# A change to a kernel

A Trainium2 kernel in raw Bass. Each change is traced through the code before it is run; then its result is given, and at the end why.

## The inputs

From the reference program:

~~~python
kernel_name = 'mk_macaron_d1_jaxref_r8_043eac'
_drawn_inputs = setup_inputs
def setup_inputs(seed: int=0):
    np.random.seed(seed)
    _w = jnp.asarray
    def _L0_attn_setup():
        import jax, jax.numpy as jnp
        import numpy as np
        from jax import lax
        N_EMBD = 128
        N_HEAD = 16
        HEAD_DIM = N_EMBD // N_HEAD
        EPS = 1e-06
        B, T = (4, 256)
        def _feature_map(x):
            return jax.nn.elu(x) + 1.0
        key = jax.random.key(seed)
        ks = jax.random.split(key, 5)
        scale = 1.0 / np.sqrt(N_EMBD)
        return {'x': jax.random.normal(ks[0], (B, T, N_EMBD), jnp.float32), 'W_attn': jax.random.normal(ks[1], (N_EMBD, 3 * N_EMBD), jnp.float32) * scale, 'b_attn': jax.random.normal(ks[2], (3 * N_EMBD,), jnp.float32) * 0.01, 'W_proj': jax.random.normal(ks[3], (N_EMBD, N_EMBD), jnp.float32) * scale, 'b_proj': jax.random.normal(ks[4], (N_EMBD,), jnp.float32) * 0.01}
    _L0_attn_in = _L0_attn_setup()
    def _L0_ffn_setup():
        import jax, jax.numpy as jnp
        import numpy as np
        B, S = (4, 64)
        H = 128
        I = 352
        E = 8
        K = 2
        IS = 176
        key = jax.random.key(seed)
        ks = jax.random.split(key, 8)
        def init(k, shape, fan_in):
            return (jax.random.normal(k, shape, jnp.float32) / np.sqrt(fan_in)).astype(jnp.float32)
        return {'hidden_states': jax.random.normal(ks[0], (B, S, H), jnp.float32), 'gate_w': init(ks[1], (H, E), H), 'Wg': init(ks[2], (E, H, I), H), 'Wu': init(ks[3], (E, H, I), H), 'Wd': init(ks[4], (E, I, H), I), 'Sg': init(ks[5], (H, IS), H), 'Su': init(ks[6], (H, IS), H), 'Sd': init(ks[7], (IS, H), IS)}
    _L0_ffn_in = _L0_ffn_setup()
    _d = {'L0_attn_x': _L0_attn_in['x'], 'L0_attn_W_attn': _L0_attn_in['W_attn'], 'L0_attn_b_attn': _L0_attn_in['b_attn'], 'L0_attn_W_proj': _L0_attn_in['W_proj'], 'L0_attn_b_proj': _L0_attn_in['b_proj'], 'L0_ffn_gate_w': _L0_ffn_in['gate_w'], 'L0_ffn_Wg': _L0_ffn_in['Wg'], 'L0_ffn_Wu': _L0_ffn_in['Wu'], 'L0_ffn_Wd': _L0_ffn_in['Wd'], 'L0_ffn_Sg': _L0_ffn_in['Sg'], 'L0_ffn_Su': _L0_ffn_in['Su'], 'L0_ffn_Sd': _L0_ffn_in['Sd']}
    _x0 = _d['L0_attn_x']
    _d['L0_attn_x'] = jax.random.normal(jax.random.fold_in(jax.random.key(seed), 1), (32, 256, 128), dtype=_x0.dtype)
    del _x0
    return _d
def setup_inputs(seed=0):
    import zlib
    import numpy as np
    out = dict(_drawn_inputs(seed))
    spreads = {}
    factors = {'L0_attn_b_attn': 3.526, 'L0_attn_b_proj': 3.795}
    for name, (base, spread) in spreads.items():
        noise = np.random.default_rng([zlib.crc32(name.encode()), seed]).standard_normal(out[name].shape)
        drawn = base * np.exp(spread * noise) if base else spread * noise
        out[name] = jnp.asarray(drawn.astype(out[name].dtype))
    for name, factor in factors.items():
        out[name] = (out[name] * factor).astype(out[name].dtype)
    return out
~~~

## The kernel

This version passes the check below. Parts that the changes do not touch are left out, as marked.

~~~python
from contextlib import ExitStack
import concourse.bass as bass
from concourse import mybir
F32, F16, I32, U32 = mybir.dt.float32, mybir.dt.float16, mybir.dt.int32, mybir.dt.uint32
ALU = mybir.AluOpType
ACT = mybir.ActivationFunctionType
AX = mybir.AxisListType
P = 128
D = 128
E = 8
K = 2
FI = 352
FS = 176
B, S = 32, 256
T = B * S
TILE = P
NJ = 4
GT = NJ * TILE
NG = T // GT
HEADS, HD = 16, 8
BLK = 256
HALVES = BLK // P
NBLK = T * K // BLK + E
NC = 3
FP = NC * P
SC = 2
UNITS = SC * 2
SW = FS // SC
REGION = T + BLK
ROWS = E * REGION + E * BLK
WORDS = 130
NOTOK = float(1 << 20)
SX, SWT, SH, SY, SBIAS = 10, 8, 2, 4, 10
EPS_LN, EPS_DEN = 1e-5, 1e-6
VD = HD + 1
KVW = HEADS * HD * VD
PHASES = 5
def macaron(nc, x, w_attn, b_attn, w_proj, b_proj, gate_w, wg, wu, wd, sg, su, sd, out):
    ctx = ExitStack()
    with ctx:
        def sb(name, shape, dt=F32):
            return ctx.enter_context(nc.sbuf_tensor(name, shape, dt))
        def ps(name, shape, dt=F32):
            return ctx.enter_context(nc.psum_tensor(name, shape, dt))
        def sem(name):
            return ctx.enter_context(nc.semaphore(name))
        routed = nc.dram_tensor("routed_rows", (ROWS, WORDS), F32).ap()
        result = nc.dram_tensor("expert_results", (K * T, D), F32).ap()
        X = sb("X", [P, T // P * D])
        PR = sb("PR", [P, NG * NJ * K])
        WG = sb("WG", [P, 2, E * FP], F16)
        WU = sb("WU", [P, 2, E * FP], F16)
        WD = sb("WD", [P, 2, E * NC * D], F16)
        GW = sb("GW", [P, 2, E], F16)
        SGW = sb("SGW", [P, 2, FS], F16)
        SUW = sb("SUW", [P, 2, FS], F16)
        SDW = sb("SDW", [P, 2, SC * D], F16)
        AW = sb("AW", [P, 2, 3 * D], F16)
        PW = sb("PW", [P, 2, D], F16)
        WSIZE = E * NC * D
# ... lines 61 to 76 left out
        before = sb("before", [P, P], F16)
# ... lines 78 to 129 left out
        Y = [reused("p (k j d) -> p k j d", k=K, j=NJ, d=D) for u in range(2)]
# ... lines 131 to 145 left out
        PSUM = ps("PSUM", [P, 8 * 512])
        def bank(n, m=1):
            return PSUM[:, 512 * n:512 * (n + m)]
        PT = bank(0).bitcast(F16)
        PL = bank(1)
        PG = [bank(2), bank(3)]
        PO = bank(4)
        KV0 = (3 * 512 - KVW) // 2
        PKV = bank(5, 3)[:, KV0:KV0 + KVW]
        PE_T = bank(7).bitcast(F16)
        PE_Y = bank(6)
# ... lines 157 to 160 left out
        s_xn, s_hi, s_lo, s_pt, s_xT = sem("s_xn"), sem("s_hi"), sem("s_lo"), sem("s_pt"), sem("s_xT")
        s_lg, s_chosen, s_pos, s_route = sem("s_lg"), sem("s_chosen"), sem("s_pos"), sem("s_route")
        s_vtop, s_th = sem("s_vtop"), sem("s_th")
        s_sgu, s_ssil, s_sh32, s_shhi, s_sh, s_so, s_sdone = (
            sem("s_sgu"), sem("s_ssil"), sem("s_sh32"), sem("s_shhi"), sem("s_sh"), sem("s_so"), sem("s_sdone"))
        s_scat = [sem("s_scat0"), sem("s_scat1")]
        s_base, s_pad, s_tab = sem("s_base"), sem("s_pad"), sem("s_tab")
# ... lines 168 to 173 left out
        s_Y = [sem("s_Y0"), sem("s_Y1")]
        s_comb, s_weighed, s_dev = sem("s_comb"), sem("s_weighed"), sem("s_dev")
        s_axn, s_ahi, s_alo, s_at, s_aT = sem("s_axn"), sem("s_ahi"), sem("s_alo"), sem("s_at"), sem("s_aT")
        s_qkv, s_qkvb, s_phi, s_kv, s_cum, s_cumu = (
            sem("s_qkv"), sem("s_qkvb"), sem("s_phi"), sem("s_kv"), sem("s_cum"), sem("s_cumu"))
        s_y32, s_yhi, s_ylo, s_yt, s_yT, s_ao, s_adone = (
            sem("s_y32"), sem("s_yhi"), sem("s_ylo"), sem("s_yt"), sem("s_yT"), sem("s_ao"), sem("s_adone"))
        s_out = sem("s_out")
        def wait(eng, s, v):
            if not isinstance(v, int) or v > 0:
                eng.wait_ge(s, v)
        def phase_end(eng, n):
            eng.drain().then_inc(s_phase, 1)
            eng.wait_ge(s_phase, PHASES * n)
        def pairs(eng, first, last, step):
            step(first, 0)
            step(first + 1, 1)
            with eng.Fori(0, (last - first) // 2 - 2) as i:
                step(i * 2 + (first + 2), 0)
                step(i * 2 + (first + 3), 1)
            step(last - 2, 0)
            step(last - 1, 1)
        def streams_of(eng, step):
            step(-2, 0, False, False, True)
            step(-1, 1, False, True, True)
            step(0, 0, True, True, True)
            with eng.Fori(0, (NG - 4) // 2) as i:
                step(i * 2 + 1, 1, True, True, True)
                step(i * 2 + 2, 0, True, True, True)
            step(NG - 3, 1, True, True, True)
            step(NG - 2, 0, True, True, False)
            step(NG - 1, 1, True, False, False)
        def SLOT(n, u):
            first = f_state[0] == 0
            return u if first else 0
        def cols(n, width, at=0, size=None):
            return bass.ds(n * width + at, width if size is None else size)
        def X3(n):
            return X[:, cols(n, GT)].rearrange("p (j d) -> p j d", j=NJ)
        block = ctx.enter_context(nc.Block())
        @block.sync
        def _(sp):
            def tokens(ap, g):
                return ap[g * GT:(g + 1) * GT, :].rearrange("(j p) d -> p j d", p=P)
            sp.dma_start(X3(0), tokens(x, 0)).then_inc(s_x0, 16)
            sp.dma_start(X3(1), tokens(x, 1)).then_inc(s_x0, 16)
            o = 0
            for w, n in ((gate_w, E), (sg, FS), (su, FS), (w_attn, 3 * D), (w_proj, D)):
                sp.dma_start(small_w[:, o:o + n], w).then_inc(s_load0, 16)
                o += n
            for c in range(SC):
                sp.dma_start(small_w[0:SW, o:o + D], sd[c * SW:(c + 1) * SW, :]).then_inc(s_load0, 16)
                o += D
# ... lines 227 to 248 left out
                def step(n, u):
                    m = n - f * NBLK
                    wait(sp, s_eT, n - 1)
                    wait(sp, s_placed, n - 1)
                    at = sp.value_load(row_i[0:1, bass.ds(m, 1)], min_val=0, max_val=ROWS - BLK)
                    sp.dma_start(xe[u][:, :, :], routed[bass.ds(at, BLK), :].rearrange("(h p) w -> p h w", p=P)
                                 ).then_inc(s_xe[u], 16)
                return step
            def load_results(n, u):
                wait(sp, s_comb, n - 1)
                for k in range(K):
                    g = n % NG if isinstance(n, int) else n - n_off[0]
                    sp.dma_start(Y[u][:, k, :, :],
                                 result[bass.ds(g * GT + k * T, GT), :].rearrange("(j p) d -> p j d", p=P)
                                 ).then_inc(s_Y[u], 16)
# ... lines 264 to 276 left out
            def store(n, u):
                g = n - NG
                sp.wait_ge(s_comb, n + 1)
                sp.dma_start(out[bass.ds(g * GT, GT), :].rearrange("(j p) d -> p j d", p=P), X3(g)).then_inc(s_out, 16)
            load_results(NG, 0)
# ... lines 282 to 290 left out
        def _(pool):
# ... lines 292 to 313 left out
            pool.iota(expert_no[:, :, :], [[0, NJ], [1, E]], base=0, channel_multiplier=0,
                      allow_small_or_imprecise_dtypes=True)
            pool.iota(block_no[:, :], [[1, NBLK]], base=0, channel_multiplier=0,
                      allow_small_or_imprecise_dtypes=True)
            pool.iota(region0[:, :], [[REGION, E]], base=0, channel_multiplier=0,
                      allow_small_or_imprecise_dtypes=True)
            for u in range(2):
                pool.iota(row[u][:, :, WORDS - 2], [[TILE, NJ]], base=u * GT, channel_multiplier=1,
                          allow_small_or_imprecise_dtypes=True)
            pool.drain().then_inc(s_const2, 1)
            def scatter(n, u):
                pool.wait_ge(s_route, n + 1)
                pool.tensor_tensor(dstc[:, :, :], dstf[u][:, :, :],
                                   ones32[:, 0:K * NJ].rearrange("p (k j) -> p k j", k=K), ALU.mult)
                pool.drain()
                pool.tensor_copy(idx[u][:, :, :], dstc[:, :, :])
                pool.drain()
                for k in range(K):
                    for j in range(NJ):
                        pool.indirect_dma_start(routed, bass.IndirectOffsetOnAxis(ap=idx[u][:, k, j:j + 1], axis=0),
                                                row[u][:, j, :], None).then_inc(s_scat[u], 16)
            def results(n, u):
                pool.wait_ge(s_eyb, n + 1)
                pool.tensor_tensor(carrier[:, u:u + 1], ones32[:, 0:1], ones32[:, 0:1], ALU.mult).then_inc(s_carrier, 1)
                for h in range(HALVES):
                    pool.indirect_dma_start(result, bass.IndirectOffsetOnAxis(ap=eidx[u][:, h:h + 1], axis=0),
                                            ey[u][:, h, :], None, bounds_check=K * T - 1, oob_is_err=False
                                            ).then_inc(s_res[u], 16)
            def low(n, dst, slot, high, s_high, s_low):
                pool.wait_ge(s_high, n + 1)
                pool.tensor_tensor(dst, xn[:, slot, :, :], high, ALU.subtract).then_inc(s_low, 1)
            def outer(m, q, a):
                pool.wait_ge(s_phi, m * 2 + (q + 1))
                k4 = qk[:, q, a, D:2 * D].rearrange("p (h i j) -> p h i j", h=HEADS, j=1).to_broadcast([P, HEADS, HD, VD])
                v4 = val[:, q, a, :, :].rearrange("p h (i j) -> p h i j", i=1).to_broadcast([P, HEADS, HD, VD])
                pool.tensor_tensor(kv[:, q, a, :].rearrange("p (h i j) -> p h i j", h=HEADS, i=HD), k4, v4, ALU.mult
                                   ).then_inc(s_kv, 1)
            def combine(g, u):
                pool.wait_ge(s_weighed, g + 1)
                for k in range(K):
                    pool.tensor_tensor(X3(g), X3(g), Y[u][:, k, :, :], ALU.add)
                    last = pool.drain()
                last.then_inc(s_comb, 1)
            def row_low(n, u):
                low(n, row[u][:, :, D // 2:D].bitcast(F16), SLOT(n, u), row[u][:, :, 0:D // 2].bitcast(F16), s_hi, s_lo)
            f_now = [0]
            for f in range(2):
                f_now[0] = f_state[0] = f
                if f == 0:
                    pairs(pool, 0, NG, scatter)
                else:
                    def step(m, u, route, attend, ready):
                        if attend:
                            outer(m + 1, 1, 0)
                        if route:
                            row_low(m + NG, u)
                        if attend:
                            outer(m + 1, 1, 1)
                        if ready:
                            low(m + 2, xa[:, 1, :, :], 1, xa[:, 0, :, :], s_ahi, s_alo)
                            if not (isinstance(m, int) and m == NG - 3):
                                combine(m + 3, 1 - u)
                            outer(m + 2, 0, 0)
                            outer(m + 2, 0, 1)
                        if route:
                            scatter(m + NG, u)
                    for q in range(2):
                        pool.memset(val[:, q, :, :, HD:VD], 1.0)
                    combine(0, 0)
                    streams_of(pool, step)
                for u in range(2):
                    pool.wait_ge(s_scat[u], 16 * K * NJ * NG // 2 * (f + 1))
                phase_end(pool, 2 * f + 1)
                pairs(pool, f * NBLK, (f + 1) * NBLK, results)
                for u in range(2):
                    pool.wait_ge(s_res[u], 16 * HALVES * NBLK // 2 * (f + 1))
                phase_end(pool, 2 * f + 2)
        @block.scalar
        def _(act):
            def part(dst, src):
                act.activation(dst, src, ACT.Copy, scale=float(2 ** SWT))
            act.wait_ge(s_load0, 16 * 11)
            act.wait_ge(s_wprep, 1)
            o = 0
            for w, n in ((GW, E), (SGW, FS), (SUW, FS), (AW, 3 * D), (PW, D)):
                part(w[:, 0, :], small_w[:, o:o + n])
                o += n
            part(SDW[0:SW, 0, :], small_w[0:SW, o:o + SC * D])
            act.activation(bias[:, :], bias_f[:, :], ACT.Copy, scale=2.0 ** SBIAS)
            act.drain().then_inc(s_whi, 1)
            def expert_weights(n):
                act.wait_ge(s_wload[n], 16 if n < 2 else 16 * NC)
                if n < 2:
                    W = (WG, WU)[n]
                    part(W[:, 0, :].rearrange("p (e i) -> p e i", e=E)[:, :, 0:FI],
                         expert_w[n][:, 0:E * FI].rearrange("p (e i) -> p e i", e=E))
                else:
                    v, w = (a.rearrange("p (e c h) -> p e c h", e=E, c=NC) for a in (expert_w[2][:, :], WD[:, 0, :]))
                    part(w[:, :, 0:NC - 1, :], v[:, :, 0:NC - 1, :])
                    part(w[0:FI - 2 * P, :, NC - 1, :], v[0:FI - 2 * P, :, NC - 1, :])
                act.drain().then_inc(s_whi, 1)
# ... lines 415 to 420 left out
            def norm(n, u, g):
                act.wait_ge(s_dev, n - u + 2 if f_state[0] == 0 else g + (NG + 3))
                normalize(SLOT(n, u), g)
            def high(n, u):
                wait(act, s_scat[u], (n - u) * (16 * K * NJ // 2))
                act.activation(row[u][:, :, 0:D // 2].bitcast(F16), xn[:, SLOT(n, u), :, :], ACT.Copy).then_inc(s_hi, 1)
            def evacuate(n, u):
                act.wait_ge(s_pt, n + 1)
                act.activation(xT[u][:, :, :], PT[:, :].rearrange("p (a t) -> p a t", a=2), ACT.Copy).then_inc(s_xT, 1)
            def shared_silu(n, c, h):
                act.wait_ge(s_sgu, n * UNITS + (c * 2 + h + 1))
                act.activation(ssil[:, c, h * GT // 2:(h + 1) * GT // 2], PG[h][0:SW, 0:GT // 2], ACT.Silu,
                               scale=2.0 ** -(SX + SWT)).then_inc(s_ssil, 1)
            def shared_high(n):
                act.wait_ge(s_sh32, n * UNITS + UNITS)
                wait(act, s_so, n)
                act.activation(shT[:, 0, :, :], sh32[:, :, :], ACT.Copy).then_inc(s_shhi, 1)
            def tanh(n):
                act.wait_ge(s_vtop, n + 1)
                act.activation(th[:, :], margin[:, :], ACT.Tanh, scale=0.5 * 2.0 ** -(SX + SWT)).then_inc(s_th, 1)
            def norm_high(m):
                act.wait_ge(s_dev, m + (NG + 1))
                normalize(1, m)
                act.activation(xa[:, 0, :, :], xn[:, 1, :, :], ACT.Copy).then_inc(s_ahi, 1)
            def norm_evacuate(m):
                act.wait_ge(s_at, m + 1)
                act.activation(xaT[:, :, :], PT[:, :].rearrange("p (a t) -> p a t", a=2), ACT.Copy).then_inc(s_aT, 1)
            def features(m, q, a):
                act.wait_ge(s_qkv, m * NJ + (2 * q + a + 1))
                z = PG[a]
                act.activation(relu[:, q, a, :], z[:, 0:2 * D], ACT.Relu, scale=2.0 ** -(SX + SWT))
                act.activation(expo[:, q, a, :], z[:, 0:2 * D], ACT.Exp, scale=2.0 ** -(SX + SWT))
                act.activation(val[:, q, a, :, 0:HD], z[:, 2 * D:3 * D].rearrange("p (h j) -> p h j", h=HEADS), ACT.Copy,
                               scale=2.0 ** -(SX + SWT)).then_inc(s_qkvb, 1)
            def weigh(g, u):
                act.wait_ge(s_Y[u], (g - u) * (16 * K // 2) + 16 * K)
                for k in range(K):
                    for j in range(NJ):
                        last = act.activation(Y[u][:, k, j, :], Y[u][:, k, j, :], ACT.Copy,
                                              scale=PR[:, cols(g, NJ * K, j * K + k, 1)])
                last.then_inc(s_weighed, 1)
            def y_high(m):
                act.wait_ge(s_y32, m + 1)
                act.activation(ya[:, 0, :, :], y32[:, :, :], ACT.Copy, scale=float(2 ** SY)).then_inc(s_yhi, 1)
            def y_evacuate(m):
                act.wait_ge(s_yt, m + 1)
                act.activation(yaT[:, :, :], PT[:, :].rearrange("p (a t) -> p a t", a=2), ACT.Copy).then_inc(s_yT, 1)
            def silu(n, u):
                act.wait_ge(s_egu, n + 1)
                act.activation(esil[u][:, :], PSUM[:, 1536 * u:1536 * u + 768], ACT.Silu,
                               scale=2.0 ** -(SX + SWT)).then_inc(s_esil, 1)
            def hi(n, u):
                act.wait_ge(s_eh32, n + 1)
                act.activation(ehT[u][:, 0, :, :], eh32[u][:, :].rearrange("p (c t) -> p c t", c=NC), ACT.Copy
                               ).then_inc(s_ehi, 1)
# ... lines 476 to 482 left out
            def res_value(n, u):
                return (n - u) * (16 * HALVES // 2)
            def experts(f):
                n0, n1 = f * NBLK, (f + 1) * NBLK
                def step(n, u):
                    silu(n, u)
                    hi(n - 1, 1 - u)
                    results(n - 2, u)
                silu(n0, 0)
                silu(n0 + 1, 1)
                hi(n0, 0)
                step(n0 + 2, 0)
                step(n0 + 3, 1)
                with act.Fori(0, (NBLK - 4) // 2) as i:
                    step(i * 2 + (n0 + 4), 0)
                    step(i * 2 + (n0 + 5), 1)
                hi(n1 - 1, 1)
                results(n1 - 2, 0)
                results(n1 - 1, 1)
            def first_ffn(n, u):
                edge = isinstance(n, int)
                ahead = not (edge and n == NG - 1)
                if ahead:
                    norm(n + 1, 1 - u, n + 1)
                for h in range(2):
                    shared_silu(n, 0, h)
                tanh(n)
                if ahead:
                    high(n + 1, 1 - u)
                for h in range(2):
                    shared_silu(n, 1, h)
                if ahead:
                    evacuate(n + 1, 1 - u)
                shared_high(n)
                if edge and n < 2:
                    expert_weights(n)
                if edge and n == NG - 2:
                    expert_weights(2)
            def streams(m, u, route, attend, ready):
                n = m + NG
                if route:
                    norm(n, u, m)
                    high(n, u)
                if ready:
                    norm_high(m + 2)
                if route:
                    evacuate(n, u)
                if ready:
                    norm_evacuate(m + 2)
                    if not (isinstance(m, int) and m == NG - 3):
                        weigh(m + 3, 1 - u)
                    for q in range(2):
                        for a in range(2):
                            features(m + 2, q, a)
                if attend:
                    y_high(m + 1)
                if route:
                    tanh(n)
                    for h in range(2):
                        shared_silu(n, 0, h)
                if attend:
                    y_evacuate(m + 1)
                if route:
                    for h in range(2):
                        shared_silu(n, 1, h)
                    shared_high(n)
            f_state[0] = 0
            norm(0, 0, 0)
            high(0, 0)
            evacuate(0, 0)
            pairs(act, 0, NG, first_ffn)
            phase_end(act, 1)
            experts(0)
            phase_end(act, 2)
            f_state[0] = 1
            weigh(0, 0)
            streams_of(act, streams)
            phase_end(act, 3)
            experts(1)
            phase_end(act, 4)
        @block.tensor
        def _(pe):
            def product(dst, a, b, start=True, stop=True):
                pe.matmul(dst, a[0], b[0], start=start, stop=False)
                pe.matmul(dst, a[0], b[1], start=False, stop=False)
                return pe.matmul(dst, a[1], b[0], start=False, stop=stop)
            def transpose_group(src, s):
                for part in range(2):
# ... lines 571 to 573 left out
            def transposes(n, u, m=None):
                pe.wait_ge(s_lo, n + 1)
                if m is None:
                    wait(pe, s_xT, n)
                else:
                    pe.wait_ge(s_yT, m + 1)
                transpose_group(lambda part, j: row[u][:, j, part * D // 2:(part + 1) * D // 2].bitcast(F16), s_pt)
            def logits(n, u):
                pe.wait_ge(s_xT, n + 1)
                for j in range(NJ):
                    t = slice(j * P, (j + 1) * P)
                    for a, b in ((0, 0), (0, 1), (1, 0), (1, 1)):
                        mm = pe.matmul(PL[:, j * E:(j + 1) * E], xT[u][:, a, t], GW[:, b, :], start=(a + b == 0), stop=(a + b == 2))
                mm.then_inc(s_lg, 1)
            def gate_up(n, u, c, h, last=False):
                i = c * 2 + h
                if c == 1 or f_state[0] == 0 or last:
                    wait(pe, s_sh32, n * UNITS + (i - 1))
                w = slice(c * SW, (c + 1) * SW)
                t = slice(h * GT // 2, (h + 1) * GT // 2)
                xh = [xT[u][:, a, t] for a in range(2)]
                product(PG[h][0:SW, 0:GT // 2], [SGW[:, 0, w], SGW[:, 1, w]], xh)
                product(PG[h][0:SW, GT // 2:GT], [SUW[:, 0, w], SUW[:, 1, w]], xh).then_inc(s_sgu, 1)
            def positions(n):
                pe.wait_ge(s_chosen, n + 1)
                pos = PL[:, 64:64 + (NJ + 1) * E]
                ch = chosen[:, :, :].rearrange("p j e -> p (j e)")
                pe.matmul(pos[:, 0:NJ * E], before[:, :], ch, start=True, stop=False, skip_group_check=True)
                for d in range(1, NJ + 1):
                    mm = pe.matmul(pos[:, d * E:(NJ + 1) * E], ones16[:, :], ch[:, 0:(NJ + 1 - d) * E], start=False,
                                   stop=(d == NJ), skip_group_check=True)
                mm.then_inc(s_pos, 1)
            def down(n, m=None):
                pe.wait_ge(s_sh, n + 1)
                if m is None:
                    wait(pe, s_sdone, n)
                else:
                    pe.wait_ge(s_adone, m + 1)
                for j in range(NJ):
                    t = slice(j * P, (j + 1) * P)
                    for c in range(SC):
                        h = slice(c * D, (c + 1) * D)
                        mm = product(PO[:, j * D:(j + 1) * D], [shT[:, 0, c, t], shT[:, 1, c, t]],
                                     [SDW[0:SW, 0, h], SDW[0:SW, 1, h]], start=(c == 0), stop=(c == SC - 1))
                mm.then_inc(s_so, 1)
            def attention_transposes(m):
                pe.wait_ge(s_alo, m + 1)
                if not isinstance(m, int) or m > 1:
                    pe.wait_ge(s_xT, m + (NG - 1))
                transpose_group(lambda part, j: xa[:, part, j, :], s_at)
            def qkv_products(m, q, a):
                j = 2 * q + a
                if q == 0:
                    pe.wait_ge(s_aT, m + 1)
                    if not isinstance(m, int) or m > 2:
                        pe.wait_ge(s_sh32, (m + (NG - 2)) * UNITS)
                    else:
                        wait(pe, s_qkvb, m * NJ)
                else:
                    pe.wait_ge(s_qkvb, m * NJ + (a + 1))
                t = slice(j * P, (j + 1) * P)
                pe.matmul(PG[a][:, 0:3 * D], rows_a[:, :], bias[:, 0:3 * D], start=True, stop=False)
                product(PG[a][:, 0:3 * D], [xaT[:, 0, t], xaT[:, 1, t]], [AW[:, 0, :], AW[:, 1, :]], start=False
                        ).then_inc(s_qkv, 1)
            def running_sums(m, q, a):
                j = 2 * q + a
                pe.wait_ge(s_kv, m * NJ + (j + 1))
                wait(pe, s_cumu, m * NJ + j)
                for lo, hi in ((0, 512 - KV0), (512 - KV0, 1024 - KV0), (1024 - KV0, KVW)):
                    mm = pe.matmul(PKV[:, lo:hi], upto[:, :], kv[:, q, a, lo:hi], start=True, stop=(a == 0))
                    if a:
                        mm = pe.matmul(PKV[:, lo:hi], ones32[:, :], kv[:, q, 0, lo:hi], start=False, stop=True)
                mm.then_inc(s_cum, 1)
            def y_transposes(m, ready):
                pe.wait_ge(s_ylo, m + 1)
                if ready:
                    pe.wait_ge(s_aT, m + 2)
                transpose_group(lambda part, j: ya[:, part, j, :], s_yt)
            def project(m):
                pe.wait_ge(s_yT, m + 1)
                if not isinstance(m, int) or m > 1:
                    pe.wait_ge(s_sdone, m + (NG - 1))
                for j in range(NJ):
                    t = slice(j * P, (j + 1) * P)
                    pe.matmul(PO[:, j * D:(j + 1) * D], rows_p[:, :], bias[:, 3 * D:4 * D], start=True, stop=False)
                    mm = product(PO[:, j * D:(j + 1) * D], [yaT[:, 0, t], yaT[:, 1, t]], [PW[:, 0, :], PW[:, 1, :]],
                                 start=False)
                mm.then_inc(s_ao, 1)
            def block_transposes(n, u):
# ... lines 663 to 693 left out
            def experts(f):
                n0, n1 = f * NBLK, (f + 1) * NBLK
                def step(n, u, e, e_down=None, ahead=True):
                    if ahead:
                        block_transposes(n + 1, 1 - u)
                    block_gate_up(n, u, e)
                    if e_down is not None:
                        block_down(n - 2, u, e_down)
                e = experts_of(0, 2)
                block_transposes(n0, 0)
                step(n0, 0, e[0])
                step(n0 + 1, 1, e[1])
                with pe.Fori(0, (NBLK - 4) // 4) as i:
                    e = experts_of(i * 4, 6)
                    for b in range(4):
                        step(i * 4 + (n0 + 2 + b), b % 2, e[b + 2], e[b])
                e = experts_of(NBLK - 4, 4)
                step(n1 - 2, 0, e[2], e[0])
                step(n1 - 1, 1, e[3], e[1], ahead=False)
                block_down(n1 - 2, 0, e[2])
                block_down(n1 - 1, 1, e[3])
            pe.wait_ge(s_const2, 1)
            pe.wait_ge(s_wprep, 2)
            def first_ffn(n, u):
                positions(n)
                if not isinstance(n, int) or n > 0:
                    down(n - 1)
                for h in range(2):
                    gate_up(n, u, 1, h)
                if not isinstance(n, int) or n < NG - 1:
                    transposes(n + 1, 1 - u)
                    logits(n + 1, 1 - u)
                    for h in range(2):
                        gate_up(n + 1, 1 - u, 0, h)
            def streams(m, u, route, attend, ready):
                n = m + NG
                if attend:
                    running_sums(m + 1, 0, 1)
                    running_sums(m + 1, 1, 0)
                if route:
                    transposes(n, u, m)
                if ready:
                    attention_transposes(m + 2)
                if route:
                    logits(n, u)
                if attend:
                    running_sums(m + 1, 1, 1)
                if route:
                    positions(n)
                if ready:
                    for q in range(2):
                        for a in range(2):
                            qkv_products(m + 2, q, a)
                if route:
                    if ready:
                        pe.wait_ge(s_qkvb, (m + 2) * NJ + NJ)
                    for h in range(2):
                        gate_up(n, u, 0, h, last=not ready)
                if attend:
                    y_transposes(m + 1, ready)
                if route:
                    for h in range(2):
                        gate_up(n, u, 1, h)
                if attend:
                    project(m + 1)
                if ready:
                    running_sums(m + 2, 0, 0)
                if route:
                    down(n, m + 1 if attend else m)
            f_state[0] = 0
            transposes(0, 0)
            logits(0, 0)
            for h in range(2):
                gate_up(0, 0, 0, h)
            pairs(pe, 0, NG, first_ffn)
            down(NG - 1)
            phase_end(pe, 1)
            experts(0)
            phase_end(pe, 2)
            f_state[0] = 1
            streams_of(pe, streams)
            phase_end(pe, 3)
            experts(1)
            phase_end(pe, 4)
        @block.vector
        def _(dve):
            def low(dst, src, high, scale):
                return dve.scalar_tensor_tensor(out=dst, in0=src, scalar=float(2 ** scale), in1=high,
                                                op0=ALU.mult, op1=ALU.subtract)
            def e3(ap, n):
                return ap.rearrange("p (e i) -> p e i", e=E)[:, :, 0:n]
# ... lines 785 to 790 left out
            for w, n in ((GW, E), (SGW, FS), (SUW, FS), (AW, 3 * D), (PW, D)):
                low(w[:, 1, :], small_w[:, o:o + n], w[:, 0, :], SWT)
                o += n
            low(SDW[0:SW, 1, :], small_w[0:SW, o:o + SC * D], SDW[0:SW, 0, :], SWT)
            low(bias_l[:, :], bias_f[:, :], bias[:, :], SBIAS)
            dve.drain()
# ... lines 797 to 801 left out
            def expert_weights(n):
                dve.wait_ge(s_whi, n + 2)
                if n < 2:
                    W = (WG, WU)[n]
                    low(e3(W[:, 1, :], FI), expert_w[n][:, 0:E * FI].rearrange("p (e i) -> p e i", e=E), e3(W[:, 0, :], FI), SWT)
                else:
                    v, h, l = (a.rearrange("p (e c h) -> p e c h", e=E, c=NC) for a in (expert_w[2][:, :], WD[:, 0, :], WD[:, 1, :]))
                    low(l[:, :, 0:NC - 1, :], v[:, :, 0:NC - 1, :], h[:, :, 0:NC - 1, :], SWT)
                    q = FI - 2 * P
                    low(l[0:q, :, NC - 1, :], v[0:q, :, NC - 1, :], h[0:q, :, NC - 1, :], SWT)
            def moments(slot, g):
                xs = X3(g)
                for j in range(NJ):
                    dve.bn_stats(stats[:, slot, j, :], xs[:, j, :])
                dve.drain()
                for j in range(NJ):
                    dve.bn_aggr(mv[:, slot, j, :], stats[:, slot, j, :])
            def deviations(count):
                v, y, a = var[:, :, :], rstd[:, :, :], newton[:, :, :]
                dve.drain()
                dve.tensor_scalar(v, mv[:, :, :, 1], EPS_LN, 2.0 ** (-2 * SX), ALU.add, ALU.mult)
                dve.drain()
                dve.tensor_single_scalar(a.bitcast(I32), v.bitcast(I32), 1, ALU.arith_shift_right)
                dve.drain()
                dve.tensor_scalar(y.bitcast(I32), a.bitcast(I32), -1.0, float(0x5f3759df), ALU.mult, ALU.add)
                dve.drain()
                for _ in range(3):
                    dve.tensor_tensor(a, y, y, ALU.mult)
                    dve.drain()
                    dve.scalar_tensor_tensor(out=a, in0=a, scalar=-0.5, in1=v, op0=ALU.mult, op1=ALU.mult)
                    dve.drain()
                    dve.scalar_tensor_tensor(out=y, in0=a, scalar=1.5, in1=y, op0=ALU.add, op1=ALU.mult)
                    dve.drain()
                dve.scalar_tensor_tensor(out=shift[:, :, :], in0=mv[:, :, :, 0], scalar=-1.0, in1=y, op0=ALU.mult,
                                         op1=ALU.mult).then_inc(s_dev, count)
            def choose(n, u, g):
# ... lines 838 to 855 left out
                dve.tensor_tensor(chosen[:, :, :], pick[:, 0, :, :], pick[:, 1, :, :], ALU.add).then_inc(s_chosen, 1)
            def place(n, u, g):
                dve.wait_ge(s_pos, n + 1)
                pos = PL[:, 64:64 + (NJ + 1) * E].rearrange("p (j e) -> p j e", j=NJ + 1)
                bj = base[:, :].rearrange("p (j e) -> p j e", j=1).to_broadcast([P, NJ, E])
                dve.tensor_tensor(posb[:, :, :], pos[:, 0:NJ, :], bj, ALU.add)
                dve.drain()
                dve.tensor_tensor(base[:, :], base[:, :], pos[:, NJ, :], ALU.add)
                pb = posb[:, :, :].rearrange("p (k j) e -> p k j e", k=1).to_broadcast([P, K, NJ, E])
                dve.tensor_tensor(pk[:, :, :, :], pick[:, :, :, :], pb, ALU.mult)
                dve.drain()
                dve.tensor_reduce(dstf[u][:, :, :], pk[:, :, :, :], AX.X, ALU.add).then_inc(s_route, 1)
            def probabilities(n, g):
                dve.wait_ge(s_th, n + 1)
                pr = PR[:, cols(g, NJ * K)].rearrange("p (j k) -> p j k", k=K)
                for k in range(K):
                    dve.tensor_scalar(pr[:, :, k], th[:, :], 0.5 - k, 0.5, ALU.mult, ALU.add)
            def shared(n, c, h):
                dve.wait_ge(s_ssil, n * UNITS + (c * 2 + h + 1))
                t = slice(h * GT // 2, (h + 1) * GT // 2)
                dve.scalar_tensor_tensor(out=sh32[:, c, t], in0=PG[h][0:SW, GT // 2:GT], scalar=2.0 ** (SH - SX - SWT),
                                         in1=ssil[:, c, t], op0=ALU.mult, op1=ALU.mult).then_inc(s_sh32, 1)
            def shared_low(n):
                dve.wait_ge(s_shhi, n + 1)
                low(shT[:, 1, :, :], sh32[:, :, :], shT[:, 0, :, :], 0).then_inc(s_sh, 1)
            def shared_add(n, g):
                dve.wait_ge(s_so, n + 1)
                xg = X[:, cols(g, GT)]
                dve.scalar_tensor_tensor(out=xg, in0=PO[:, :], scalar=0.5 * 2.0 ** -(SH + SWT), in1=xg,
                                         op0=ALU.mult, op1=ALU.add).then_inc(s_sdone, 1)
            def tables(f):
                dve.drain()
# ... lines 888 to 940 left out
            def experts(f):
                n0, n1 = f * NBLK, (f + 1) * NBLK
                def step(n, u, ahead=True):
                    if ahead:
                        block_in(n + 1, 1 - u, n + 1 - n0)
                    block_low(n - 1, 1 - u)
                    block_mult(n, u)
                block_in(n0, 0, 0)
                block_in(n0 + 1, 1, 1)
                block_mult(n0, 0)
                block_in(n0 + 2, 0, 2)
                block_low(n0, 0)
                block_mult(n0 + 1, 1)
                with dve.Fori(0, (NBLK - 4) // 2) as i:
                    step(i * 2 + (n0 + 2), 0)
                    step(i * 2 + (n0 + 3), 1)
                step(n1 - 2, 0)
                step(n1 - 1, 1, ahead=False)
                block_low(n1 - 1, 1)
            def combine(n, u, g):
                dve.wait_ge(s_Y[u], (n - u) * (16 * K // 2) + 16 * K)
                xs = X3(g)
                for k in range(K):
                    for j in range(NJ):
                        dve.scalar_tensor_tensor(out=xs[:, j, :], in0=Y[u][:, k, j, :],
                                                 scalar=PR[:, cols(g, NJ * K, j * K + k, 1)], in1=xs[:, j, :],
                                                 op0=ALU.mult, op1=ALU.add)
                    if k == 0:
                        dve.drain()
                dve.drain().then_inc(s_comb, 1)
            def features(m, q):
                dve.wait_ge(s_qkvb, m * NJ + (2 * q + 2))
                dve.scalar_tensor_tensor(out=qk[:, q, :, :], in0=expo[:, q, :, :], scalar=1.0, in1=relu[:, q, :, :],
                                         op0=ALU.min, op1=ALU.add).then_inc(s_phi, 1)
            def attend(m, q, a):
                j = 2 * q + a
                dve.wait_ge(s_cum, m * NJ + (j + 1))
                q4 = qk[:, q, a, 0:D].rearrange("p (h i j) -> p h i j", h=HEADS, j=1).to_broadcast([P, HEADS, HD, VD])
                dve.tensor_tensor(prod[:, a, :].rearrange("p (h i j) -> p h i j", h=HEADS, i=HD),
                                  PKV[:, :].rearrange("p (h i j) -> p h i j", h=HEADS, i=HD), q4, ALU.mult).then_inc(s_cumu, 1)
                dve.drain()
                dve.tensor_reduce(num[:, j, :, :], prod[:, a, :].rearrange("p (h i j) -> p h j i", h=HEADS, i=HD),
                                  AX.X, ALU.add)
            def divide(m):
                dve.drain()
                dve.tensor_scalar(rden[:, :, :], num[:, :, :, HD], EPS_DEN, None, ALU.add)
                dve.drain()
                dve.reciprocal(rden[:, :, :], rden[:, :, :])
                dve.drain()
                dve.tensor_tensor(y32[:, :, :].rearrange("p j (h i) -> p j h i", h=HEADS), num[:, :, :, 0:HD],
                                  rden[:, :, :].rearrange("p j (h i) -> p j h i", i=1).to_broadcast([P, NJ, HEADS, HD]),
                                  ALU.mult).then_inc(s_y32, 1)
            def y_low(m):
                dve.wait_ge(s_yhi, m + 1)
                low(ya[:, 1, :, :], y32[:, :, :], ya[:, 0, :, :], SY).then_inc(s_ylo, 1)
            def attention_add(m):
                dve.wait_ge(s_ao, m + 1)
                xg = X[:, cols(m, GT)]
                dve.scalar_tensor_tensor(out=xg, in0=PO[:, :], scalar=2.0 ** -(SY + SWT), in1=xg, op0=ALU.mult,
                                         op1=ALU.add).then_inc(s_adone, 1)
                dve.drain()
# ... lines 1002 to 1007 left out
            def first_ffn(n, u):
                edge = isinstance(n, int)
                ahead = not (edge and n == NG - 1)
                choose(n, u, n)
                if not (edge and n == 0):
                    shared_low(n - 1)
                place(n, u, n)
                for h in range(2):
                    shared(n, 0, h)
                probabilities(n, n)
                if ahead:
                    row_low(n + 1, 1 - u)
                for h in range(2):
                    shared(n, 1, h)
                if not (edge and n == 0):
                    shared_add(n - 1, n - 1)
                if u == 0 and not (edge and n == NG - 2):
                    if edge and n == 0:
                        dve.wait_ge(s_x1, 16 * (NG - 2))
                    moments(0, n + 2)
                    moments(1, n + 3)
                    deviations(2)
                if edge and n < 2:
                    expert_weights(n)
                if edge and n == NG - 2:
                    expert_weights(2)
            f_state[0] = 0
            moments(0, 0)
            moments(1, 1)
            deviations(2)
            row_low(0, 0)
            pairs(dve, 0, NG, first_ffn)
            shared_low(NG - 1)
            shared_add(NG - 1, NG - 1)
            tables(0)
            phase_end(dve, 1)
            experts(0)
            phase_end(dve, 2)
            def streams(m, u, route, attending, ready):
                n = m + NG
                if route:
                    moments(0, m)
                if ready:
                    dve.wait_ge(s_comb, m + 3)
                    moments(1, m + 2)
                deviations(1)
                if attending:
                    attend(m + 1, 0, 1)
                    attend(m + 1, 1, 0)
                if route:
                    choose(n, u, m)
                if attending:
                    attend(m + 1, 1, 1)
                    divide(m + 1)
                if ready:
                    features(m + 2, 0)
                    features(m + 2, 1)
                if route:
                    place(n, u, m)
                    probabilities(n, m)
                if attending:
                    y_low(m + 1)
                if route:
                    for c in range(SC):
                        for h in range(2):
                            shared(n, c, h)
                if attending:
                    attention_add(m + 1)
                if route:
                    shared_low(n)
                if ready:
                    attend(m + 2, 0, 0)
                if route:
                    shared_add(n, m)
            f_state[0] = 1
            for u in range(2):
                dve.tensor_scalar(row[u][:, :, WORDS - 2], row[u][:, :, WORDS - 2], float(-T), None, ALU.add)
            streams_of(dve, streams)
            tables(1)
            phase_end(dve, 3)
            experts(1)
            phase_end(dve, 4)
            pairs(dve, NG, 2 * NG, lambda n, u: combine(n, u, n - NG))
_INS = ['L0_attn_x', 'L0_attn_W_attn', 'L0_attn_b_attn', 'L0_attn_W_proj', 'L0_attn_b_proj', 'L0_ffn_gate_w',
        'L0_ffn_Wg', 'L0_ffn_Wu', 'L0_ffn_Wd', 'L0_ffn_Sg', 'L0_ffn_Su', 'L0_ffn_Sd']
def kernel(**inputs):
    import numpy as _np
    import concourse.bacc as _bacc
    from concourse import mybir as _mybir
    from concourse.bass_utils import run_bass_kernel_spmd as _run
    nc = _bacc.Bacc("TRN2", target_bir_lowering=False, num_devices=1)
    arrays, args = {}, []
    for name in _INS:
        a = _np.ascontiguousarray(inputs[name])
        if name == 'L0_attn_x':
            a = a.reshape(T, D)
        arrays[f"in_{name}_dram"] = a
        args.append(nc.dram_tensor(f"in_{name}_dram", a.shape, _mybir.dt.from_np(a.dtype), kind="ExternalInput").ap())
    args.append(nc.dram_tensor("out_0_dram", (T, D), _mybir.dt.float32, kind="ExternalOutput").ap())
# ... lines 1107 to 1110 left out
~~~

## The check

Each version is built for the chip and then run in the instruction-level simulator with its race detector on. The run must end, and the outputs must be finite and agree with the reference within bounds. A version can fail by a data race, a semaphore race, a deadlock, NaN or inf, wrong values, a read of memory that it has not written, or a refusal by the build. The simulator fills memory that was never written with NaN and refuses most reads of bytes that still belong to an earlier tile.

## Change 1, to the kernel above

~~~diff
--- before.py
+++ after.py
@@ -194,15 +194,16 @@
             step(last - 2, 0)
             step(last - 1, 1)
         def streams_of(eng, step):
-            step(-2, 0, False, False, True)
-            step(-1, 1, False, True, True)
-            step(0, 0, True, True, True)
+            step(-2, 0, False, False, True, False)
+            step(-1, 1, False, True, True, False)
+            step(0, 0, True, True, True, False)
             with eng.Fori(0, (NG - 4) // 2) as i:
-                step(i * 2 + 1, 1, True, True, True)
-                step(i * 2 + 2, 0, True, True, True)
-            step(NG - 3, 1, True, True, True)
-            step(NG - 2, 0, True, True, False)
-            step(NG - 1, 1, True, False, False)
+                step(i * 2 + 1, 1, True, True, True, True)
+                step(i * 2 + 2, 0, True, True, True, True)
+            step(NG - 3, 1, True, True, True, True)
+            step(NG - 2, 0, True, True, False, True)
+            step(NG - 1, 1, True, False, False, True)
+            step(NG, 0, False, False, False, True)
         def SLOT(n, u):
             first = f_state[0] == 0
             return u if first else 0
@@ -362,7 +363,7 @@
                 if f == 0:
                     pairs(pool, 0, NG, scatter)
                 else:
-                    def step(m, u, route, attend, ready):
+                    def step(m, u, route, attend, ready, settle):
                         if attend:
                             outer(m + 1, 1, 0)
                         if route:
@@ -371,12 +372,13 @@
                             outer(m + 1, 1, 1)
                         if ready:
                             low(m + 2, xa[:, 1, :, :], 1, xa[:, 0, :, :], s_ahi, s_alo)
+                        if settle:
+                            scatter(m + (NG - 1), 1 - u)
+                        if ready:
                             if not (isinstance(m, int) and m == NG - 3):
                                 combine(m + 3, 1 - u)
                             outer(m + 2, 0, 0)
                             outer(m + 2, 0, 1)
-                        if route:
-                            scatter(m + NG, u)
                     for q in range(2):
                         pool.memset(val[:, q, :, :, HD:VD], 1.0)
                     combine(0, 0)
@@ -518,7 +520,7 @@
                     expert_weights(n)
                 if edge and n == NG - 2:
                     expert_weights(2)
-            def streams(m, u, route, attend, ready):
+            def streams(m, u, route, attend, ready, settle):
                 n = m + NG
                 if route:
                     norm(n, u, m)
@@ -527,8 +529,14 @@
                     norm_high(m + 2)
                 if route:
                     evacuate(n, u)
+                if settle:
+                    for h in range(2):
+                        shared_silu(n - 1, 1, h)
                 if ready:
                     norm_evacuate(m + 2)
+                if settle:
+                    shared_high(n - 1)
+                if ready:
                     if not (isinstance(m, int) and m == NG - 3):
                         weigh(m + 3, 1 - u)
                     for q in range(2):
@@ -536,16 +544,11 @@
                             features(m + 2, q, a)
                 if attend:
                     y_high(m + 1)
+                    y_evacuate(m + 1)
                 if route:
                     tanh(n)
                     for h in range(2):
                         shared_silu(n, 0, h)
-                if attend:
-                    y_evacuate(m + 1)
-                if route:
-                    for h in range(2):
-                        shared_silu(n, 1, h)
-                    shared_high(n)
             f_state[0] = 0
             norm(0, 0, 0)
             high(0, 0)
@@ -725,17 +728,19 @@
                     logits(n + 1, 1 - u)
                     for h in range(2):
                         gate_up(n + 1, 1 - u, 0, h)
-            def streams(m, u, route, attend, ready):
+            def streams(m, u, route, attend, ready, settle):
                 n = m + NG
                 if attend:
                     running_sums(m + 1, 0, 1)
                     running_sums(m + 1, 1, 0)
+                if settle:
+                    for h in range(2):
+                        gate_up(n - 1, 1 - u, 1, h)
                 if route:
                     transposes(n, u, m)
+                    logits(n, u)
                 if ready:
                     attention_transposes(m + 2)
-                if route:
-                    logits(n, u)
                 if attend:
                     running_sums(m + 1, 1, 1)
                 if route:
@@ -744,22 +749,23 @@
                     for q in range(2):
                         for a in range(2):
                             qkv_products(m + 2, q, a)
+                if settle:
+                    if isinstance(m, int) and m == NG:
+                        pe.wait_ge(s_sdone, n - 1)
+                        down(n - 1, m - 1)
+                    else:
+                        down(n - 1, m)
+                if attend:
+                    y_transposes(m + 1, ready)
                 if route:
                     if ready:
                         pe.wait_ge(s_qkvb, (m + 2) * NJ + NJ)
                     for h in range(2):
                         gate_up(n, u, 0, h, last=not ready)
                 if attend:
-                    y_transposes(m + 1, ready)
-                if route:
-                    for h in range(2):
-                        gate_up(n, u, 1, h)
-                if attend:
                     project(m + 1)
                 if ready:
                     running_sums(m + 2, 0, 0)
-                if route:
-                    down(n, m + 1 if attend else m)
             f_state[0] = 0
             transposes(0, 0)
             logits(0, 0)
@@ -1043,45 +1049,51 @@
             phase_end(dve, 1)
             experts(0)
             phase_end(dve, 2)
-            def streams(m, u, route, attending, ready):
+            def streams(m, u, route, attending, ready, settle):
                 n = m + NG
                 if route:
                     moments(0, m)
-                if ready:
-                    dve.wait_ge(s_comb, m + 3)
-                    moments(1, m + 2)
-                deviations(1)
+                if route or ready:
+                    deviations(1)
                 if attending:
                     attend(m + 1, 0, 1)
+                if settle:
+                    for h in range(2):
+                        shared(n - 1, 0, h)
+                    place(n - 1, 1 - u, m - 1)
+                    probabilities(n - 1, m - 1)
+                if attending:
                     attend(m + 1, 1, 0)
+                if settle:
+                    for h in range(2):
+                        shared(n - 1, 1, h)
                 if route:
                     choose(n, u, m)
+                if settle:
+                    shared_low(n - 1)
                 if attending:
                     attend(m + 1, 1, 1)
                     divide(m + 1)
                 if ready:
                     features(m + 2, 0)
-                    features(m + 2, 1)
-                if route:
-                    place(n, u, m)
-                    probabilities(n, m)
                 if attending:
                     y_low(m + 1)
-                if route:
-                    for c in range(SC):
-                        for h in range(2):
-                            shared(n, c, h)
+                if ready:
+                    features(m + 2, 1)
+                if settle:
+                    shared_add(n - 1, m - 1)
+                if ready and not (isinstance(m, int) and m == NG - 3):
+                    dve.wait_ge(s_comb, m + 4)
+                    moments(1, m + 3)
                 if attending:
                     attention_add(m + 1)
-                if route:
-                    shared_low(n)
                 if ready:
                     attend(m + 2, 0, 0)
-                if route:
-                    shared_add(n, m)
             f_state[0] = 1
             for u in range(2):
                 dve.tensor_scalar(row[u][:, :, WORDS - 2], row[u][:, :, WORDS - 2], float(-T), None, ALU.add)
+            dve.wait_ge(s_comb, 1)
+            moments(1, 0)
             streams_of(dve, streams)
             tables(1)
             phase_end(dve, 3)
~~~

### Trace

1. Hunks in order.
- `streams_of` gains a sixth argument `settle` and a step `m = NG`. With NG = 16 the trips are m = -2, -1, 0, the loop 1..12, then 13, 14, 15, 16; `settle` is true for m = 1..16.
- Pool: `scatter(n, u)` becomes `scatter(m + 15, 1 - u)` before `combine`; touches dstf, dstc, idx, row, s_route, s_scat.
- ACT: second-half `shared_silu` and `shared_high` move one step later; `y_evacuate` moves ahead of `tanh`. Touches PG (banks 2, 3), ssil, shT, PT (bank 0).
- PE: `gate_up(n-1, 1-u, 1, h)` and `down(n-1, ...)` move one step later; `logits` precedes `attention_transposes`; `y_transposes` precedes `gate_up(n, u, 0)`. Touches PG, PT, PL (bank 1), PO (bank 4).
- DVE: shared, place, probabilities, shared_low and shared_add are delayed by one step; `moments(1, ·)` runs one step early, with a prologue `moments(1, 0)`.

2. Coverage. The delayed calls at m = 1..16 serve n-1 = 16..31, exactly the second pass's sixteen groups. At m = 16, u = 0 gives 1-u = 1, the parity of group 31. In the loop, odd m has u = 1 and group m+15 is even, so slot 0 is right.

3. s_dev. The first pass raises it by 2 eight times, giving 16. The second raises it at m = -2..15, so after step m it is m+19. `norm` waits `g + (NG + 3)` = m+19; `norm_high(m+2)` waits m+2+17 = m+19. The skipped `deviations` at m = 16 has no reader.

4. Are the early moments the right ones? The prologue fills slot 1 for group 0, used by `deviations` at m = -2. Step m fills group m+3, which step m+1 needs as (m+1)+2. `s_comb >= m+4` means `combine(m+3)` is done. At m = 13 both `combine` and the wait are skipped. Next, `moments(0, m)` follows `attention_add(m)` of the previous step, which ends in a drain. Overwriting the printed rstd and shift is held off by `choose(n)` through logits (s_lg, its wait unseen) and by `features` through s_qkvb; `normalize` itself is left out.

5. Deadlock, middle trip m = 5, n = 21. PE needs s_sh32 81 and 82 for `gate_up(20,·,1,h)`: DVE's `shared(20,0,h)`, fed by ACT's silu at m = 4. Transposes need s_lo 22 (Pool `row_low(21)`) and s_yT 6 (ACT at m = 4). ACT evacuates, then takes s_sgu 83 and 84, then s_at 8. `shared_high(20)` needs s_sh32 84 and s_so 20, the earlier `down(19)`. DVE `place(20)` needs s_pos 21 from m = 4. `choose(21)` needs the logits. `positions(21)` needs s_chosen 22, then qkv waits s_sh32 `(7+14)*4` = 84, met before choose. `down(20, 5)` needs s_sh 21 and s_adone 6. DVE `shared_add` needs s_so 21. Then s_comb 9 needs Pool `scatter(20)` (s_route 21, already given) and `weigh(8)`, which ACT reaches before its features. `project(6)` needs s_sdone 21 and s_yT 7; the latter comes from y_low, issued before DVE's comb wait. No cycle.

6. Ends. At m = 0, qkv(2) takes the branch `wait(pe, s_qkvb, 8)`, and no gate_up stands in PG yet. `project(1)` has no sdone wait, but `positions(16)` waited on chosen, issued after `attention_add(0)`. At m = 14, `last=True` makes `gate_up(30,·,0,h)` wait s_sh32 119 and 120, which are `shared(29,1,h)`. At m = 16, PE waits s_sdone 31 (`shared_add(30)`) and s_adone 16, then runs `down(31)`. All are reachable.

7. PT. `transposes(n)` waits s_yT m+1; `attention_transposes(m+2)` waits s_xT `m+2+15` = n+1; `y_transposes(m+1)` waits s_aT m+3. At m = 14, without ready, `logits(30)` already waited s_xT 31. Closed.

8. SBUF lifetimes. xT[u] is now read by `gate_up(n,u,1)` at m+1; it is rewritten at m+2 after a transpose that follows that read on PE and signals s_pt. shT[0] is guarded by `wait(act, s_so, n)`. The chosen tile is rewritten only after `place(n-1)` waited s_pos. th is read by probabilities before the `choose` that releases the next tanh. row[u] is guarded by s_scat: `high(n,u)` needs `scatter(n-2)`, issued by Pool at m-1. dstf[u] is rewritten two steps later, after DVE waits derived from later Pool work.

9. val and kv. ACT rewrites val after s_at, which follows s_alo, issued after Pool's `outer(m+1,1,1)`. `outer(m+2,0,·)` waits s_phi, raised after DVE attended all four j of m+1. `y_evacuate(m+1)` rewrites yaT after s_yt, which follows `project(m)` on PE.

10. PO. `down(n-1)` follows `attention_add(m)` by s_adone; `project(m+1)` follows `shared_add(n-1)` by s_sdone. Closed in both directions.

11. PL. `place(n-1)` now reads `PL[:, 64:104]` during step m, while PE writes `PL[:, 0:32]` in `logits(n)`. Does anything order them? The nearest wait is s_sh32 `(n-1)*4+2`, from `shared(n-1,0,1)`, which stands just before place on DVE. s_lo and s_xT do not pass through place. So the bank is shared with no semaphore edge. The bytes differ: the rewrite of columns 64:104 by `positions(n)` waits s_chosen, issued after place. In time, PE after that wait still runs six 256-column matmuls, the transpose group, and a wait for ACT's evacuation before logits. DVE needs only two short PSUM reads. The Trainium skill's PSUM page makes a collision a matter of simultaneous access to a bank and quadrant; here simultaneity looks remote, yet a bank-granular ordering check could object.

12. Operands keep their engines and memories, and no new tile appears. Values follow the same per-group arithmetic: combine, attention_add, shared_add in that order on each X group. base updates still run in group order.

13. Weighing. Waits are met, counts line up, and byte-level accesses are ordered. The riskiest new access is place's PL read beside the next logits. Its bytes are closed by `pe.wait_ge(s_chosen, n + 1)`, and its bank is separated only by time. The forecast is a pass, with a bank-conflict report as the main alternative.

Verdict before the run: it passes the check (chance of passing: 68 in 100).

### Result

The version failed with a data race.

~~~text
PsumBankConflict: PSUM bank conflict (core 0): PE WRITE(PSUM) and the earlier DVE READ(PSUM) both use PSUM bank 1, partitions 0-31, and nothing orders them: the earlier instruction is DVE instruction #1220 and engine PE is only synchronized with DVE instructions through #1218.
Prior Instruction I-7133 : DVE TensorTensor out=[dt.float32@base_set:[[8, 128], [1, 8]]] in=[dt.float32@base_set:[[8, 128], [1, 8]], dt.float32@PSUM_set+608:[[4096, 128], [1, 8]]] op=AluOpType.add 
Current Instruction I-4343 :  PE Matmult wait:S[s_xT]>=R[PE_tmp_4330] out=[dt.float32@PSUM_set+512:[[4096, 128], [1, 8]]] in=[dt.float16@GW_set:[[16, 128], [1, 8]], dt.float16@xT1_set:[[1024, 128], [1, 128]]] start_tensor_calc=True stop_tensor_calc=False tile_size=(128, 128) tile_position=(0, 0) 
~~~

## Trying a fix

Step 11 found this. DVE's `PSUM_set+608`, column 96 of bank 1, is the `base` update in `place(n-1)`; PE's `PSUM_set+512` is `logits(n)`. DVE #1220 lies past #1218. PE needs an edge from `place(n-1)`; its final reduction, after a drain, already raises `s_route` to n.

~~~diff
--- before.py
+++ after.py
@@ -739,4 +739,5 @@
                 if route:
                     transposes(n, u, m)
+                    pe.wait_ge(s_route, n)
                     logits(n, u)
                 if ready:
~~~

After `s_route` reaches n, both PSUM reads of `place(n-1)` are complete before `logits(n)` writes. At m = 0 the first pass already supplied 16. Later, `place(n-1)` needs `positions(n-1)` from the previous PE step and work preceding the new wait, so no cycle appears. All increments come from DVE in group order. The remaining risk is a second ordering fault elsewhere in the shifted stages; the recounted PSUM banks and slots make a pass likely. Chance of passing: 85 in 100.

The patched version passed the check.

In this run the race detector reported no unordered access; the patched version was not run on a chip. The patch cures the fault and keeps the whole change. `logits(n, u)` gives up overlap with the rest of `place(n - 1)`, including its SBUF multiply and reduction, which the bank did not require. Moving `place` back ahead of `shared(n - 1, 0, h)` would be another place to mend, untested.

## Why change 1 failed

The deciding rule comes from the message: two engines touching one PSUM bank on the same partitions must be ordered, whatever the bytes. The Trainium skill's PSUM page likewise says to guard by bank × quadrant.

In the original kernel, `place(n, u, m)` preceded all `shared(n, c, h)`, so the s_sh32 waits of `gate_up(n, u, 1, h)` covered it before the next logits.

On a chip the order is truly missing, but the page's collision needs simultaneous access. PE first does six matmuls, transposes and a wait for ACT's evacuation, so harm is possible but not shown (not run).

The trace in hindsight. Step 11 found the exact pair and wrote "So the bank is shared with no semaphore edge", then set it aside because "simultaneity looks remote". Step 13 repeated this as "its bank is separated only by time" and still forecast a pass.

The unchecked assumption was that elapsed time or disjoint columns could stand for an order.

The printed code sufficed: comparing DVE's new order with the old one, where `place` preceded `shared(n, 0, 0)`, would have shown the lost cover.

The counts in steps 3, 5, 6 and 10 hold.

To carry over. When a consumer that reads PSUM is moved behind the increments that used to cover it, find for every other engine's next access to that bank in the same 32-partition quadrants a wait that, directly or through other engines, reaches the read's completion. Disjoint columns and long intervening work do not replace that wait.
